# A change to a kernel

A Trainium2 kernel in raw Bass. Each change is traced through the code before it is run; then its result is given, and at the end why.

## The inputs

From the reference program:

~~~python
kernel_name = 'mk_adaln_attn_ffn_d1_seqx_r8_23c13e'
~~~

The reference program's inputs, by name, type and shape:

~~~text
x: float32 [32, 32, 256]
cond_2048: float32 [32, 256]
L0_cond_ada_w: float32 [256, 1536]
L0_cond_ada_b: float32 [1536]
L0_cond_qkv_w: float32 [256, 6144]
L0_cond_qkv_b: float32 [6144]
L0_cond_out_w: float32 [2048, 256]
L0_cond_out_b: float32 [256]
L0_cond_ffn_w1: float32 [256, 1024]
L0_cond_ffn_b1: float32 [1024]
L0_cond_ffn_w2: float32 [1024, 256]
L0_cond_ffn_b2: float32 [256]
L0_attn_Wz: float32 [256, 256]
L0_attn_bz: float32 [256]
L0_attn_Wn: float32 [256, 256]
L0_attn_bn: float32 [256]
L0_cond2_coupling: float32 [256, 256]
L0_cond2_bias: float32 [256]
L0_ffn_Wr: float32 [16, 256]
L0_ffn_br: float32 [16]
L0_ffn_W1: float32 [1024, 256]
L0_ffn_W2: float32 [256, 1024]
~~~

## The kernel

This version passes the check below. Parts that the changes do not touch are left out, as marked.

~~~python
from contextlib import ExitStack
import concourse.bass as bass
from concourse import mybir
ALU = mybir.AluOpType
ACT = mybir.ActivationFunctionType
F32 = mybir.dt.float32
F16 = mybir.dt.float16
BF16 = mybir.dt.bfloat16
I32 = mybir.dt.int32
ROOT_SEED = 0x5F3759DF
AX_X = mybir.AxisListType.X
P = 128
B, T, D = 32, 32, 256
N = B * T
KB = D // P
H, DH = 16, 128
QUAD = 4
NQUAD = H // QUAD
HALF = N // 2
NH = N // HALF
G = N // P
NB4 = P // T
MLP = 4 * D
MB = MLP // P
# ... lines 25 to 27 left out
DT, EPSILON, ALPHA, BETA, CLAMP = 0.01, 0.08, 0.7, 0.8, 20.0
UNROLL = 4
STAGE_H = (0.5 * DT, 0.5 * DT, DT, DT / 6.0)
CSCALE = 64.0
Q_UNIT = tuple(h / CSCALE for h in STAGE_H)
# ... lines 33 to 52 left out
NBANK = 5
# ... lines 54 to 66 left out
def build(nc, xtok, xT, condT, ada_w, vecs, gate_b, out_b, gate_rows, br, wqk, wv, wo, ffn_w1, ffn_w2, wzT, wnT, coupT, wrT, w1T, w2T, out):
    with ExitStack() as ctx:
        def sb(name, shape, dt=F32):
            return ctx.enter_context(nc.sbuf_tensor(name, shape, dt))
        def sem(name):
            return ctx.enter_context(nc.semaphore(name))
        bank = [ctx.enter_context(nc.psum_tensor(f"bank{i}", [P, 512], F32)) for i in range(NBANK)]
        score = ctx.enter_context(nc.psum_tensor("score", [P, 2, 512], F32))
        spare = ctx.enter_context(nc.psum_tensor("spare", [P, 512], F32))
        x_sb = sb("x_sb", [P, KB, N])
# ... lines 77 to 101 left out
        eps = sb("eps", [P, 1])
# ... lines 103 to 105 left out
        big = sb("big", [P, 2 * 4096])
# ... lines 107 to 109 left out
        drive = sb("drive", [P, KB, N])
        drive_flat = drive[:].rearrange("p k n -> p (k n)")
        ao_sb = sb("ao_sb", [P, QUAD, N])
# ... lines 113 to 125 left out
        tok_rstd = sb("tok_rstd", [P, G])
        tok_tmp = sb("tok_tmp", [P, G])
# ... lines 128 to 137 left out
        sc = sb("sc", [P, G, T])
# ... lines 139 to 144 left out
        hb = sb("hb", [P, KB])
        b2_scaled = sb("b2_scaled", [P, KB])
        bn_neg = sb("bn_neg", [P, KB])
        bn_twice = sb("bn_twice", [P, KB])
# ... lines 149 to 153 left out
        tn = sb("tn", [P, HALF])
        heads_of = (nn_[:], tn[:])
        nneg_of = (tn[:], square[:, 0])
        npos = sb("npos", [P, HALF])
        za = sb("za", [P, HALF])
# ... lines 159 to 163 left out
        h_half = big[:, 0:MB * P].rearrange("p (a n) -> p a n", a=2)
        h_pair = big[:, MB * P:2 * MB * P].bitcast(F16).rearrange("p (c m n) -> p c m n", c=2, m=MB)
        hid_pair = big[:, :].bitcast(F16).rearrange("p (m c n) -> p m c n", m=MB, c=2)
        gelu_of = (npos[:], za[:], var[:, 1], rstd[:, 0], rstd[:, 1])
        NGELU = len(gelu_of)
        EARLY, LATE = slice(0, 2 * UNROLL), slice(2 * UNROLL, T)
        NBH = B // NH
        NE, NL = NBH * 2 * UNROLL, NBH * (T - 2 * UNROLL)
# ... lines 172 to 180 stand in the diff
        scaled_eye = sb("scaled_eye", [P, P], F16)
        ps = sb("ps", [P, KB * B])
        pscaled = sb("pscaled", [P, 4, KB * B])
        q_group = sb("q_group", [P, KB, UNROLL, B])
        q_flat = q_group[:].rearrange("p k t b -> p k (t b)")
# ... lines 186 to 190 left out
        square_q = sb("square_q", [P, KB * B])
# ... lines 192 to 194 left out
        q_high = sb("q_high", [P, KB, P], F16)
        q_low = sb("q_low", [P, KB, P], F16)
# ... lines 197 to 200 left out
        dropx = ao_sb[:].rearrange("p j n -> p (j n)").bitcast(BF16)[:, 0:MLP]
# ... lines 202 to 228 left out
        dve_step = sem("dve_step")
# ... lines 230 to 232 left out
        free = [sem(f"free{i}") for i in range(NBANK)]
# ... lines 234 to 271 left out
        coup_ready = sem("coup_ready")
        x3_ready = sem("x3_ready")
        gate_in = sem("gate_in")
        z_used = sem("z_used")
        drive_high = sem("drive_high")
        drive_low = sem("drive_low")
        eye_ready = sem("eye_ready")
        tn_ready = sem("tn_ready")
# ... lines 280 to 288 stand in the diff
        seeded = sem("seeded")
        clip_ready = sem("clip_ready")
        p_scaled = sem("p_scaled")
        q_high_ready = sem("q_high_ready")
        q_low_ready = sem("q_low_ready")
        q_clipped = sem("q_clipped")
        logits_done = sem("logits_done")
        topk_step = sem("topk_step")
        dropped_ready = sem("dropped_ready")
        dropx_ready = sem("dropx_ready")
        hidden_full = sem("hidden_full")
        h_ready = sem("h_ready")
        h_high_ready = sem("h_high_ready")
        h_low_ready = sem("h_low_ready")
# ... lines 303 to 306 left out
        coupled = sem("coupled")
        p_ready = sem("p_ready")
        out_ready = sem("out_ready")
        stored = sem("stored")
        AFTER = NQUAD * USES_PER_PASS
# ... lines 312 to 315 left out
        USE_GRU = [AFTER + 3 * KB + 2 * MB, AFTER + 6 * KB + 2 * MB]
# ... lines 317 to 324 left out
        EXPAND_AT, GELU_AT, HIGH_AT = (6, 7), (9, 13), (10, 14)
        LOW_AT = {11: 0, 12: 1, 13: 2, 14: 3, 15: 4, 0: 5, 1: 6, 7: 7}
        def bank_of(use):
            return (use + (use >= AFTER)) % NBANK
        def count_of(use):
            return use // NBANK + 1 + (FIRST_USES[bank_of(use)] if use < AFTER else 0)
# ... lines 331 to 339 left out
        def mlp_arrays(t):
            t = (MLP_ORDER + tuple(range(8, 16)))[t]
            f, t = t // 4, t % 4
            if f == 0:
                half, k = t // 2, t % 2
# ... lines 345 to 353 left out
            def step(self, ins):
                ins.then_inc(self.sem, 1)
                self.n += 1
            def wait(self):
                self.eng.wait_ge(self.sem, self.base + self.n)
# ... lines 359 to 361 left out
        def _(sp):
# ... lines 363 to 375 left out
            sp.dma_start(x_sb[:], xT).then_inc(xT_loaded, 16)
            for dst, src in ((br_sb, br), (f1_sb, ffn_w1), (f2_sb, ffn_w2), (wz_sb, wzT), (wn_sb, wnT),
                             (coup_sb, coupT), (wr_sb, wrT), (w1_sb, w1T), (w2_sb, w2T)):
                sp.dma_start(dst[:], src).then_inc(late_loaded, 16)
# ... lines 380 to 403 left out
        def _(pool):
# ... lines 405 to 424 left out
            for i in range(NQUAD):
                def place_low(j):
                    if j == QUAD - 1:
                        use = (LAST_PV if i == NQUAD - 1 else USE_PV)[j - 1] + 1
                        pool.wait_ge(full[bank_of(use)], i * NPAR + count_of(use))
                    for q in range(NB4 // 2 if i == NQUAD - 1 and j == QUAD - 1 else NB4):
                        s = slice(q * T, (q + 1) * T)
                        pool.wait_ge(high_placed, i * (QUAD * NB4) + NB4 * j + q + 1)
                        nc.gpsimd.tensor_tensor(ptx[s, 1, :, s], pt[s], ptx[s, 0, :, s], ALU.subtract
                                                ).then_inc(ptx_ready, 1)
                place_low(0)
                pool.wait_ge(ptx_ready, i * (QUAD * NB4) + NB4)
                for j in range(1, QUAD):
                    place_low(j)
# ... lines 439 to 486 stand in the diff
            act.dma_start(cond_sb[:], condT).then_inc(small_loaded, 16)
            act.dma_start(adaw_sb[:, :, 0:2 * D], ada_w[:, :, 0:2 * D]).then_inc(small_loaded, 16)
            act.dma_start(vec[:], vecs).then_inc(small_loaded, 16)
            def x1_high(n):
                h = n % NH
                for k in range(KB):
                    s = slice(h * HALF, (h + 1) * HALF)
                    act.wait_ge(normed, n * KB + k + 1)
                    nc.scalar.activation(x1_pair[:, 0, k, s], drive[:, k, s], ACT.Copy).then_inc(x1_high_ready, 1)
            def weights_high(i, t):
# ... lines 497 to 500 left out
                nc.scalar.activation(pair[:, 0], w, ACT.Copy, scale=WSCALE).then_inc(w_high_ready, 1)
            act.wait_ge(eps_ready, 1)
            nc.scalar.activation(eps_log[:], eps[:], ACT.Sqrt)
            act.wait_ge(tok_var_ready, 1)
            nc.scalar.activation(tok_std[:], tok_mv[:, :, 1], ACT.Sqrt, bias=eps[:]).then_inc(tok_std_ready, 1)
            weights_high(0, 0)
            act.wait_ge(tok_shift_ready, 1)
            for g in range(G // 2, G):
                nc.scalar.activation(x_norm[:, g], x_tok[:, g], ACT.Identity, bias=tok_shift[:, g:g + 1],
                                     scale=tok_rstd[:, g:g + 1]).then_inc(late_normed, 1)
# ... lines 511 to 514 left out
            def mlp_highs(first, last):
# ... lines 516 to 522 left out
                for t in range(first, last):
                    w, high_part, _ = mlp_arrays(t)
                    nc.scalar.activation(high_part, w, ACT.Copy, scale=WSCALE).then_inc(mlp_high_ready, 1)
            act.wait_ge(ptx_cleared, 1)
            act.wait_ge(bias_ready, 3)
            for k, use in enumerate(USE_PROJ[0]):
                h, w = k // 2, k % 2
                act.wait_ge(full[bank_of(use)], 1)
                nc.scalar.activation(qk_sb[:, 0, w, 0, h * HALF:(h + 1) * HALF], bank[bank_of(use)][:], ACT.Identity,
                                     bias=head_b[:, w, 0:1]).then_inc(high_ready, 1)
                if k == 1:
                    weights_high(0, 3)
            for i in range(NQUAD):
                def high(use, dst, bias=None):
                    act.wait_ge(full[bank_of(use)], i * NPAR + count_of(use))
                    src = bank[bank_of(use)][:]
# ... lines 539 to 555 left out
                def empty_pv(j, halves=range(NH)):
                    for h in halves:
                        dst = ao_pair[:, j, 0, h * HALF:(h + 1) * HALF]
                        if j == QUAD - 1:
                            act.wait_ge(pv_full, i * NH + h + 1)
# ... lines 561 to 564 left out
                def exps(j):
                    act.wait_ge(shifted, i * QUAD + j + 1)
                    nc.scalar.activation(pe_[:], sc[:], ACT.Exp, scale=SCALE / WSCALE ** 2).then_inc(exp_ready, 1)
                def copy_scores(j, strips=NB4):
                    act.wait_ge(scores_ready, i * QUAD + j + 1)
                    for q in range(strips):
                        s = slice(q * T, (q + 1) * T)
                        nc.scalar.activation(sraw[s], s8[s, :, s], ACT.Copy).then_inc(scores_copied, 1)
                def place_high(j):
                    act.wait_ge(pt_ready, i * QUAD + j + 1)
                    for q in range(NB4):
                        s = slice(q * T, (q + 1) * T)
                        nc.scalar.activation(ptx[s, 0, :, s], pt[s], ACT.Copy).then_inc(high_placed, 1)
# ... lines 578 to 648 left out
            def empty(use, dst, func, bias=0.0, scale=1.0):
                act.wait_ge(full[bank_of(use)], count_of(use))
                nc.scalar.activation(dst, bank[bank_of(use)][:], func, bias=bias, scale=scale
                                     ).then_inc(free[bank_of(use)], 1)
            nc.scalar.activation(eps_log[:], eps[:], ACT.Sqrt)
            act.wait_ge(tok_var_ready, 1 + G // 2)
            nc.scalar.activation(tok_std[:, 0:G // 2], tok_mv[:, 0:G // 2, 1], ACT.Sqrt, bias=eps[:]).then_inc(tok_std_ready, 1)
            nc.scalar.activation(eps_gelu[:], eps[:], ACT.Gelu)
            def normalise_x2(h):
                act.wait_ge(tok_scale_ready, h + 1)
                for g in range(h * G // 2 if h else FIRST_G, (h + 1) * G // 2):
                    nc.scalar.activation(x2_norm[:, g], acc[:, g], ACT.Identity, bias=tok_shift[:, g:g + 1],
                                         scale=tok_rstd[:, g:g + 1]).then_inc(x2_normed, 1)
            def empty_x2(h):
                for k in range(KB):
                    use = USE_X2[h] + k
                    act.wait_ge(full[bank_of(use)], count_of(use))
                    nc.scalar.activation(x3[:, k, h * HALF:(h + 1) * HALF], bank[bank_of(use)][:], ACT.Copy
                                         ).then_inc(free[bank_of(use)], 1)
            normalise_x2(0)
            empty_x2(0)
            x1_high(NH)
            for h in range(NH):
                for m in range(MB):
                    n = h * MB + m
                    if n == MB:
                        normalise_x2(1)
                        mlp_highs(8, 11)
                        x1_high(NH + 1)
                        empty_x2(1)
                        mlp_highs(11, 16)
                    if n >= NGELU:
                        act.wait_ge(hid_low_ready, n - NGELU + 1)
                    use = USE_F1[h][m]
                    empty(use, gelu_of[n % NGELU], ACT.Gelu, bias=v_("ffn_b1", m), scale=1.0 / WSCALE)
# ... lines 684 to 697 stand in the diff
                                     ).then_inc(gate_in, 1)
                nc.scalar.activation(nn_of[n % 2][:, cols], src[:, cols], ACT.Relu, bias=bn_twice[:, ob:ob + 1], scale=2.0
                                     ).then_inc(ready, 1)
                act.wait_ge(gate_in, piece + 1)
                nc.scalar.activation(nneg_of[n % 2][:, cols], nneg_of[n % 2][:, cols], ACT.Tanh, scale=-0.5
                                     ).then_inc(tn_ready, 1)
            def gate_tanh(n, cols, ob, ready):
                nc.scalar.activation(tz_of[n % 2][:, cols], bank[bank_of(USE_GRU[n // KB] + 2 * ob + 1)][:, cols], ACT.Tanh,
                                     bias=hb[:, ob:ob + 1], scale=0.5).then_inc(ready, 1)
            def wait_product(use):
                act.wait_ge(full[bank_of(use)], count_of(use))
            every = slice(0, HALF)
            for ob in range(KB):
                use = USE_GRU[0] + 2 * ob
                wait_product(use)
                relu_pair(ob, ob, every, ob, bank[bank_of(use)], free[bank_of(use)])
                wait_product(use + 1)
# ... lines 715 to 746 stand in the diff
            def gelu(half):
                nc.scalar.activation(h_half[:, half], bank[half][:], ACT.Gelu, scale=1.0 / WSCALE).then_inc(h_ready, 1)
            def expand(half):
                blocks = slice(half * NBLK // 2, (half + 1) * NBLK // 2)
                nc.scalar.activation(dropx[:, half * MLP // 2:(half + 1) * MLP // 2].rearrange("p (c r) -> p c r", c=NBLK // 2),
                                     dropped[:, blocks].unsqueeze(2).broadcast_to([P, NBLK // 2, MLP // NBLK]), ACT.Copy
                                     ).then_inc(dropx_ready, 1)
# ... lines 754 to 798 stand in the diff
            def mm(dst, lhsT, rhs, start, stop, **kw):
                return nc.tensor.matmul(dst, lhsT, rhs, start=start, stop=stop, **kw)
            def parts3(dst, a, b):
                return sum3(dst, ((a, b),))
            def sum3(dst, operands, start=True, stop=True):
# ... lines 804 to 814 left out
            def unread(dst, count):
                for _ in range(count):
# ... lines 817 to 855 left out
            for h in range(NH):
                uses = USE_PROJ[0][2 * h:2 * h + 2]
                s = slice(h * HALF, (h + 1) * HALF)
                for use in uses:
                    pe.wait_ge(free[bank_of(use)], 1)
# ... lines 861 to 876 left out
            def attention_pass(i, last):
                def fill(use):
                    pe.wait_ge(free[bank_of(use)], i * NPAR + count_of(use))
                    return bank[bank_of(use)]
                def taken(use):
                    pe.wait_ge(free[bank_of(use)], i * NPAR + count_of(use) + 1)
                def project(j):
                    pe.wait_ge(split_ready, i * NSPLIT + SPLIT_ORDER.index(("qk", j)) + 1)
# ... lines 885 to 906 left out
                def values(*gs):
                    if gs[0] == 0:
                        pe.wait_ge(split_ready, i * NSPLIT + SPLIT_ORDER.index(("v", 1)) + 1)
# ... lines 910 to 915 left out
                def mix(j):
# ... lines 917 to 921 left out
                    for h in range(NH):
                        dst = score[:, h] if late else fill(use_pv[j] + h)
                        for g in range(4 * h, 4 * h + 4):
                            at = dst[:, (g % 4) * P:(g % 4 + 1) * P]
# ... lines 926 to 929 left out
                    for h in range(NH):
                        dst = score[:, h] if late else bank[bank_of(use_pv[j] + h)]
                        for g in range(4 * h, 4 * h + 4):
                            done = mm(dst[:, (g % 4) * P:(g % 4 + 1) * P], v_sb[:, g, 0, j * DH:(j + 1) * DH], ptx[:, 1, g],
                                      False, g % 4 == 3, skip_group_check=True)
                        if late:
                            done.then_inc(pv_full, 1)
                        else:
                            done.then_inc(full[bank_of(use_pv[j] + h)], 2 if j == QUAD - 2 else 1)
                def out_project(pair, c, js):
# ... lines 940 to 961 left out
                    for g in (2 * c, 2 * c + 1):
                        for n, j in enumerate(js):
                            at, begin = dst[:, g % 2 * D:(g % 2 + 1) * D], first and n == 0 and g % 2 == 0
# ... lines 965 to 967 left out
                            done = mm(at, lo, wo_pair[:, 0, j], False, end and n == len(js) - 1, skip_group_check=True)
# ... lines 969 to 1061 left out
            def output_layer(h):
                dst = [fill(USE_F2[h] + ob) for ob in range(KB)]
                def part(m, ob, c):
                    at = slice(m * D + ob * P, m * D + (ob + 1) * P)
# ... lines 1066 to 1148 left out
            def second_layer(part):
                m, ob, c = part // 6, part % 6 // 3, part % 3
                at = m * D + ob * P
# ... lines 1152 to 1239 left out
        def _(dve):
# ... lines 1241 to 1245 left out
            def mod(c, k, h):
                nb = HALF // T
# ... lines 1248 to 1441 left out
            for i in range(NQUAD):
                own.n, own.base = 0, i * STEPS + start
                last = i == NQUAD - 1
                def low(use, hi, lo, bias=None, uses=1):
# ... lines 1446 to 1631 left out
            def hidden_low(h, m):
# ... lines 1633 to 1635 left out
                V.tensor_tensor(lo, gelu_of[n % NGELU], hi, ALU.subtract).then_inc(hid_low_ready, 1)
# ... lines 1637 to 1663 left out
            def wait_full(use):
                dve.wait_ge(full[bank_of(use)], count_of(use))
            def residual(h):
                s = slice(h * HALF, (h + 1) * HALF)
                dve.wait_ge(ada2_ready, 7)
                for ob in range(KB):
# ... lines 1670 to 1672 left out
                    dve.wait_ge(free[bank_of(USE_X2[h] + ob)], count_of(USE_X2[h] + ob) + 1)
                    V.scalar_tensor_tensor(tok(tmp), tok(bank[bank_of(use)][:]), b2_scaled[:, ob:ob + 1], mod(GATE2, ob, h),
                                           ALU.add, ALU.mult).then_inc(free[bank_of(use)], 1)
                    dve.wait_ge(free[bank_of(use)], count_of(use) + 1)
                    V.tensor_tensor(x3[:, ob, s], x3[:, ob, s], tmp, ALU.add).then_inc(x3_ready, 1)
            def min_gru(n, nn_in, tz_in):
                at = slice(0, HALF)
# ... lines 1680 to 1695 left out
                V.scalar_tensor_tensor(drive[:, n, at], twice, 0.25, x_sb[:, n, at], ALU.mult, ALU.add
                                       ).then_inc(z_used, 1)
            def early_gru(ob):
                z, cand, pos, quarter, keep, state = (early_store[:, ob, w] for w in range(6))
                dve.wait_ge(early_gate, 3 * ob + 1)
                own.step(V.tensor_scalar(quarter, z, 1.0, 0.25, ALU.add, ALU.mult))
                own.step(V.tensor_scalar(keep, z, -0.5, 0.5, ALU.mult, ALU.add))
                dve.wait_ge(early_gate, 3 * ob + 3)
                own.step(V.scalar_tensor_tensor(pos, cand, 0.0, pos, ALU.min, ALU.add))
                own.wait()
                own.step(V.scalar_tensor_tensor(cand, pos, 1.0, quarter, ALU.add, ALU.mult))
                own.wait()
                keep0, cand0 = (ap.rearrange("p (b t) -> p b t", b=NBH)[:, :, 0:1] for ap in (keep, cand))
                own.step(V.scalar_tensor_tensor(cand0, keep0, 0.5, cand0, ALU.mult, ALU.add))
                own.wait()
                own.step(V.memset(keep0, 0.0))
                own.wait()
                own.step(V.tensor_tensor_scan(state, keep, cand, 0.0, ALU.mult, ALU.add))
                own.wait()
# ... lines 1715 to 1727 stand in the diff
                h, ob = n // KB, n % KB
                at = slice(ob * B + h * (B // NH), ob * B + (h + 1) * (B // NH))
                dve.wait_ge(drive_high, highs)
                V.scalar_tensor_tensor(drive_pair[:, 1, times, at],
                                       drive[:, ob, h * HALF:(h + 1) * HALF].rearrange("p (b t) -> p t b", t=T)[:, times],
# ... lines 1733 to 1738 stand in the diff
            own.step(V.tensor_scalar(c2_shifted[:], v_("c2_b"), PSHIFT, None, ALU.subtract))
            own.wait()
            for m in range(4, MB):
                hidden_low(0, m)
            heads_taken(3)
# ... lines 1744 to 1751 left out
            own.step(V.tensor_scalar(coup_rest[:], coup_sb[:], CSCALE, None, ALU.mult))
            own.wait()
            own.step(V.tensor_copy(coup_parts[0][:], coup_rest[:]))
            own.wait()
            own.step(V.tensor_tensor(coup_parts[1][:], coup_rest[:], coup_parts[0][:], ALU.subtract))
# ... lines 1757 to 1762 stand in the diff
                hidden_low(1, m)
                mlp_lows(m + MB)
            dve.wait_ge(hid_low_ready, NH * MB)
            for n in range(KB):
                use = USE_GRU[0] + 2 * n
                min_gru(n, emptied(use), emptied(use + 1))
                dve.wait_ge(z_used, n + 1)
            drive_lows(0, 1)
            drive_lows(1, 2)
            residual(1)
            V.tensor_scalar(q_group[:, :, UNROLL - 1], cub[:].rearrange("p (k b) -> p k b", k=KB), CLAMP / Q_UNIT[3],
# ... lines 1774 to 1779 stand in the diff
            dve.wait_ge(seeded, 1)
            V.tensor_scalar(score[:, 0, 0:KB * B], cond_flat, PSHIFT, -CSCALE, ALU.subtract, ALU.mult).then_inc(lin_ready, 1)
            drive_lows(3, 4, EARLY)
            H1, H2, H6 = STAGE_H[0], STAGE_H[2], STAGE_H[3]
# ... lines 1784 to 1791 left out
            def low(t, s):
                dve.wait_ge(th32_ready, 4 * t + s + 1)
                V.tensor_tensor(thlo[:], th32[:], th16[:], ALU.subtract).then_inc(lo_ready, 1)
            def low_and_cubic(t, s):
                low(t, s)
                dve.wait_ge(square_ready, 3 * t + s)
                stt(kb(cub[:]), kb(square_q[:]), cubic_shift(s) * STAGE_H[s - 1] / 3.0, q_of(s), ALU.add, ALU.mult
                    ).then_inc(cub_ready, 1)
            def cubic_shift(s):
                return -3.0 - 3.0 * OWN_Q[s] / STAGE_H[s]
            def q_of(s):
                return kb(score[:, (s - 1) % 2, 0:KB * B])
            def top_k(n, step):
                if step == 0:
# ... lines 1806 to 1812 stand in the diff
                        ins = V.match_replace(lgr[:], top8[:], lg[:], -BIG)
                    else:
                        V.tensor_scalar(dropped[:], lgr[:, 0:NBLK], -BIG, DROP, ALU.not_equal, ALU.mult
                                        ).then_inc(dropped_ready, 1)
# ... lines 1817 to 1829 stand in the diff
                if part != 0:
                    ins.then_inc(h_low_ready, 1)
            def put_out(g, ob):
                if ob == 0:
                    dve.wait_ge(out_full, g + 3)
                V.scalar_tensor_tensor(osb[:, ob, g * P:(g + 1) * P].rearrange("p (t b) -> p t b", b=B),
# ... lines 1836 to 1845 stand in the diff
                    if at in LOW_AT:
                        split_h(n, LOW_AT[at], slot)
                elif at == 5:
                    top_k(n, slot + 2)
                elif slot == 0:
                    return
                elif at in (2, 3):
                    split_q(n, at - 2)
                elif at in (9, 10) and n >= 2:
                    put_out(n - 2, at - 9)
                elif at in LOW_AT:
                    split_h(n, LOW_AT[at])
            def clip_q(t):
                dve.wait_ge(coupled, 4 * t)
                if t % UNROLL == 1:
                    dve.wait_ge(logits_done, t // UNROLL + 1)
                    dve.wait_ge(q_low_ready, KB * (t // UNROLL + 1))
# ... lines 1863 to 1869 stand in the diff
                q0, q1, q2, q3 = q_group[:, :, (t - 1) % UNROLL], q_of(1), q_of(2), q_of(3)
                i, at = t // UNROLL, 4 * (t % UNROLL)
                lined, added = [None] * 3, [None]
                def line(n, q, unit, row, out=None):
                    if lined[n] is None:
                        dve.wait_ge(p_scaled, 4 * t + n + 1)
                        src = pscaled[:, n]
                    else:
                        dve.wait_ge(dve_step, lined[n])
                        src = lin[:, n]
                    scale = row * unit / Q_UNIT[n + 1]
                    if out is None:
                        lined[n] = mark(stt(kb(lin[:, n]), q, scale, kb(src), ALU.mult, ALU.add))
                    else:
                        stt(kb(out), q, scale, kb(src), ALU.mult, ALU.add).then_inc(lin_ready, 1)
                def add_p(q, unit, row):
                    if added[0] is None:
                        dve.wait_ge(p_scaled, 4 * t + 4)
                        src = pscaled[:, 3]
                    else:
                        dve.wait_ge(dve_step, added[0])
                        src = pacc[:]
# ... lines 1892 to 1894 left out
                dve.wait_ge(q_clipped, t + 1)
                squared = mark(stt(kb(sq[:]), q0, cubic_unit, q0, ALU.mult, ALU.mult))
                group_work(i, at, 0)
                dve.wait_ge(dve_step, squared)
# ... lines 1899 to 1911 left out
                dve.wait_ge(dve_step, added[0])
# ... lines 1913 to 1917 left out
                dve.wait_ge(dve_step, added[0])
# ... lines 1919 to 1923 left out
                if t < T - 1:
                    dve.wait_ge(dve_step, added[0])
                    bounds = CSCALE * (CLAMP + PSHIFT), -CSCALE * (CLAMP - PSHIFT)
                    V.tensor_scalar(ps[:], pacc[:], *bounds, ALU.min, ALU.max).then_inc(p_ready, 1)
                    V.tensor_scalar(score[:, 0, 0:KB * B], pacc[:], *bounds, ALU.min, ALU.max).then_inc(lin_ready, 1)
# ... lines 1929 to 1984 left out
~~~

## The check

Each version is built for the chip and then run in the instruction-level simulator with its race detector on. The run must end, and the outputs must be finite and agree with the reference within bounds. A version can fail by a data race, a semaphore race, a deadlock, NaN or inf, wrong values, a read of memory that it has not written, or a refusal by the build. The simulator fills memory that was never written with NaN and refuses most reads of bytes that still belong to an earlier tile.

## Change 1, to the kernel above

~~~diff
--- before.py
+++ after.py
@@ -172,9 +172,10 @@
         parts_at = 2 * MB * P
         early_store = big[:, parts_at:parts_at + KB * 6 * NE].rearrange("p (k w n) -> p k w n", k=KB, w=6)
         parts_at += KB * 6 * NE
-        late_store = big[:, parts_at:parts_at + KB * 4 * NL].rearrange("p (k w n) -> p k w n", k=KB, w=4)
-        carry = sc[:, 0:KB, 0:NBH]
+        SPAN = T - 2 * UNROLL + 1
+        late_store = big[:, parts_at:parts_at + KB * 5 * NBH * SPAN].rearrange("p (k w b t) -> p k w b t", k=KB, w=5, b=NBH)
         half_bn = tok_tmp[:, 0:KB]
+        one_half, one_quarter = tok_tmp[:, KB:KB + 1], tok_tmp[:, KB + 1:KB + 2]
         drive_pair = sb("drive_pair", [P, 2, T, KB * B], F16)
         adaw_late = drive_pair[:].rearrange("p c t n -> p (c t n)").bitcast(F32)[:, 0:KB * 3 * D].rearrange("p (k n) -> p k n", k=KB)
         c2_shifted = sb("c2_shifted", [P, KB])
@@ -280,9 +281,7 @@
         early_full = sem("early_full")
         early_gate = sem("early_gate")
         late_tanh = sem("late_tanh")
-        late_ready = sem("late_ready")
-        late_scanned = sem("late_scanned")
-        late_split = sem("late_split")
+        late_linear = sem("late_linear")
         square_ready = sem("square_ready")
         cub_ready = sem("cub_ready")
         lin_ready = sem("lin_ready")
@@ -439,48 +438,6 @@
                 if i < NQUAD - 1:
                     pool.wait_ge(ptx_ready, i * (QUAD * NB4) + QUAD * NB4)
             pool.wait_ge(ptx_ready, NQUAD * QUAD * NB4)
-            def steps_of(ob):
-                return late_store[:, ob].rearrange("p w (b t) -> p w b t", b=NBH)
-            def later_steps(ap, ob):
-                return ap[:, ob, HALF:N].rearrange("p (b t) -> p b t", t=T)[:, :, LATE]
-            def late_terms(ob):
-                z, cand, pos, keep = (late_store[:, ob, w] for w in range(4))
-                use = USE_GRU[1] + ob
-                pool.wait_ge(free[bank_of(use)], count_of(use) + 1)
-                own.step(nc.gpsimd.tensor_scalar(keep, z, -0.5, 0.5, ALU.mult, ALU.add))
-                own.wait()
-                own.step(nc.gpsimd.tensor_scalar(z, z, 1.0, 0.25, ALU.add, ALU.mult))
-                pool.wait_ge(late_tanh, ob + 1)
-                own.step(nc.gpsimd.tensor_scalar(cand, cand, 0.0, 1.0, ALU.min, ALU.add))
-                use = USE_GRU[1] + 3 - ob
-                pool.wait_ge(free[bank_of(use)], count_of(use) + 1)
-                own.wait()
-                own.step(nc.gpsimd.tensor_tensor(cand, cand, pos, ALU.add))
-                own.wait()
-                own.step(nc.gpsimd.tensor_tensor(cand, cand, z, ALU.mult))
-                pool.wait_ge(z_used, KB + ob + 1)
-                _, cand, _, keep = (steps_of(ob)[:, w, :, 0] for w in range(4))
-                state = early_store[:, ob, 5].rearrange("p (b t) -> p b t", b=NBH)[:, :, 2 * UNROLL - 1]
-                own.step(nc.gpsimd.tensor_tensor(carry[:, ob], keep, state, ALU.mult))
-                own.wait()
-                own.step(nc.gpsimd.tensor_tensor(cand, cand, carry[:, ob], ALU.add))
-                own.wait()
-                nc.gpsimd.memset(keep, 0.0).then_inc(late_ready, 1)
-            def late_pair(ob):
-                at = slice(ob * B + NBH, (ob + 1) * B)
-                high, low = (drive_pair[:, c, LATE, at].rearrange("p t b -> p b t") for c in range(2))
-                shifted_drive = steps_of(ob)[:, 0]
-                pool.wait_ge(late_scanned, 4 * (ob + 1))
-                own.step(nc.gpsimd.tensor_tensor(later_steps(drive, ob), steps_of(ob)[:, 2], later_steps(x_sb, ob), ALU.add))
-                own.wait()
-                own.step(nc.gpsimd.tensor_scalar(shifted_drive, later_steps(drive, ob), c2_shifted[:, ob:ob + 1], None, ALU.add))
-                own.step(nc.gpsimd.tensor_scalar(high, later_steps(drive, ob), c2_shifted[:, ob:ob + 1], None, ALU.add))
-                own.wait()
-                nc.gpsimd.tensor_tensor(low, shifted_drive, high, ALU.subtract).then_inc(late_split, 1)
-            for ob in range(KB):
-                late_terms(ob)
-            for ob in range(KB):
-                late_pair(ob)
         @block.scalar
         def _(act):
             own = Own(act, act_step)
@@ -684,14 +641,14 @@
                     act.wait_ge(free[bank_of(use)], count_of(use) + 1)
                     nc.scalar.activation(hid_pair[:, m, 0, h * HALF:(h + 1) * HALF], gelu_of[n % NGELU], ACT.Copy
                                          ).then_inc(hid_high_ready, 1)
-            act.wait_ge(coup_ready, 4)
+            act.wait_ge(coup_ready, 6)
             act.wait_ge(hid_low_ready, NH * MB - 3)
-            def drive_bias(n, used, times=slice(0, T)):
+            def drive_bias(n, used, times=slice(0, T), bs=slice(0, B // NH)):
                 h, ob = n // KB, n % KB
-                nb = B // NH
+                at = ob * B + h * B // NH
                 act.wait_ge(z_used, used)
-                nc.scalar.activation(drive_pair[:, 0, times, ob * B + h * nb:ob * B + (h + 1) * nb],
-                                     drive[:, ob, h * HALF:(h + 1) * HALF].rearrange("p (b t) -> p t b", t=T)[:, times],
+                nc.scalar.activation(drive_pair[:, 0, times, at + bs.start:at + bs.stop],
+                                     drive[:, ob, h * HALF:(h + 1) * HALF].rearrange("p (b t) -> p t b", t=T)[:, times, bs],
                                      ACT.Identity, bias=c2_shifted[:, ob:ob + 1]).then_inc(drive_high, 1)
             def relu_pair(n, piece, cols, ob, src, ready):
                 nc.scalar.activation(nneg_of[n % 2][:, cols], src[:, cols], ACT.Relu, bias=bn_neg[:, ob:ob + 1], scale=-1.0
@@ -715,32 +672,53 @@
                 gate_tanh(ob, every, ob, free[bank_of(use + 1)])
             drive_bias(0, 1)
             drive_bias(1, 2)
-            def gate_values(ob, z_in, n_in, out, z_done, tanh_done, n_done):
-                nc.scalar.activation(out[:, 0], z_in, ACT.Tanh, bias=hb[:, ob:ob + 1], scale=0.5).then_inc(z_done, 1)
-                if n_done is not early_gate:
-                    wait_product(USE_GRU[1] + 3 - ob)
-                nc.scalar.activation(out[:, 1], n_in, ACT.Tanh, bias=half_bn[:, ob:ob + 1], scale=0.5).then_inc(tanh_done, 1)
-                nc.scalar.activation(out[:, 2], n_in, ACT.Relu, bias=bn_twice[:, ob:ob + 1], scale=2.0).then_inc(n_done, 1)
+            def gate_z(ob, z_in, out, done):
+                nc.scalar.activation(out, z_in, ACT.Tanh, bias=hb[:, ob:ob + 1], scale=0.5).then_inc(done, 1)
+            def gate_n(ob, n_in, tanh_out, relu_out, tanh_done, relu_done):
+                nc.scalar.activation(tanh_out, n_in, ACT.Tanh, bias=half_bn[:, ob:ob + 1], scale=0.5).then_inc(tanh_done, 1)
+                nc.scalar.activation(relu_out, n_in, ACT.Relu, bias=bn_twice[:, ob:ob + 1], scale=2.0).then_inc(relu_done, 1)
             def early_gates(ob):
                 src = (spare, score[:, 0])[ob]
                 act.wait_ge(early_full, ob + 1)
-                gate_values(ob, src[:, NE:2 * NE], src[:, 0:NE], early_store[:, ob], early_gate, early_gate, early_gate)
-            def late_gates(ob, both=True):
-                z_use, n_use = USE_GRU[1] + ob, USE_GRU[1] + 3 - ob
-                wait_product(z_use)
-                gate_values(ob, bank[bank_of(z_use)][:, 0:NL], bank[bank_of(n_use)][:, 0:NL], late_store[:, ob],
-                            free[bank_of(z_use)], late_tanh, free[bank_of(n_use)])
+                gate_z(ob, src[:, NE:2 * NE], early_store[:, ob, 0], early_gate)
+                gate_n(ob, src[:, 0:NE], early_store[:, ob, 1], early_store[:, ob, 2], early_gate, early_gate)
+            def late_part(ob, w):
+                return late_store[:, ob, w, :, 1:SPAN]
+            def late_product(use):
+                wait_product(use)
+                return bank[bank_of(use)][:, 0:NL].rearrange("p (b t) -> p b t", b=NBH)
+            def late_z(ob):
+                use = USE_GRU[1] + ob
+                gate_z(ob, late_product(use), late_part(ob, 0), free[bank_of(use)])
+            def late_tangent(ob):
+                use = USE_GRU[1] + 3 - ob
+                nc.scalar.activation(late_part(ob, 1), late_product(use), ACT.Tanh, bias=half_bn[:, ob:ob + 1], scale=0.5
+                                     ).then_inc(late_tanh, 1)
+            def late_relu(ob):
+                use = USE_GRU[1] + 3 - ob
+                nc.scalar.activation(late_part(ob, 2), late_product(use), ACT.Relu, bias=bn_twice[:, ob:ob + 1], scale=2.0
+                                     ).then_inc(free[bank_of(use)], 1)
+            def late_quarter(ob):
+                use = USE_GRU[1] + ob
+                act.wait_ge(free[bank_of(use)], count_of(use) + 1)
+                nc.scalar.activation(late_part(ob, 4), late_part(ob, 0), ACT.Identity, bias=one_quarter, scale=0.25
+                                     ).then_inc(late_linear, 1)
+            def late_keep(ob):
+                nc.scalar.activation(late_part(ob, 3), late_part(ob, 0), ACT.Identity, bias=one_half, scale=-0.5
+                                     ).then_inc(late_linear, 1)
             early_gates(0)
             early_gates(1)
-            late_gates(0)
+            late_z(0)
+            late_tangent(0)
+            late_relu(0)
             drive_bias(2, 3, EARLY)
+            late_z(1)
             drive_bias(3, 4, EARLY)
             def tanh_of(src, unit):
                 nc.scalar.activation(th16[:].rearrange("p (k b) -> p k b", k=KB), src, ACT.Tanh, scale=unit).then_inc(th16_ready, 1)
                 nc.scalar.activation(th32[:].rearrange("p (k b) -> p k b", k=KB), src, ACT.Tanh, scale=unit).then_inc(th32_ready, 1)
             act.wait_ge(q_clipped, 1)
             tanh_of(q_group[:, :, UNROLL - 1], Q_UNIT[3])
-            late_gates(1)
             ROWS = recovery_rows()
             def scale_p(j):
                 nc.scalar.activation(pscaled[:, j], ps[:], ACT.Copy, scale=ROWS[j + 1][0]).then_inc(p_scaled, 1)
@@ -754,45 +732,85 @@
             def high_half(half):
                 nc.scalar.activation(h_pair[:, 0, 4 * half:4 * half + 4].rearrange("p m n -> p (m n)"), h_half[:, half],
                                      ACT.Copy).then_inc(h_high_ready, 1)
-            with act.Fori(0, T // UNROLL) as i:
-                for u, s in ((u, s) for u in range(UNROLL) for s in range(4)):
-                    n = 4 * u + s
-                    if s == 0:
-                        act.wait_ge(p_ready, i * UNROLL + u + 1)
-                        for j in range(4):
-                            scale_p(j)
-                    if n == 1:
-                        act.wait_ge(q_clipped, i * UNROLL + 1)
-                        nc.scalar.activation(q_high[:], q_flat, ACT.Copy, scale=Q_UNIT[3]).then_inc(q_high_ready, 1)
-                    if n in EXPAND_AT:
-                        act.wait_ge(dropped_ready, i + 1)
-                        expand(EXPAND_AT.index(n))
-                    if n in GELU_AT:
-                        half = GELU_AT.index(n)
-                        act.wait_ge(hidden_full, i * 2 + half + 1)
-                        gelu(half)
-                    if n in HIGH_AT:
-                        half = HIGH_AT.index(n)
-                        act.wait_ge(h_ready, i * 2 + half + 1)
-                        high_half(half)
-                    if s == 3:
-                        act.wait_ge(q_clipped, i * UNROLL + u + 2)
-                        tanh_of(q_group[:, :, u], Q_UNIT[3])
+            front, back = slice(0, NBH // 2), slice(NBH // 2, NBH)
+            def first_round(n):
+                if n == 0:
+                    late_quarter(0)
+                elif n == 1:
+                    late_tangent(1)
+                elif n == 2:
+                    late_relu(1)
+                elif n == 3:
+                    late_keep(0)
+                elif n == 4:
+                    late_quarter(1)
+                elif n == 5:
+                    late_keep(1)
+                elif n in EXPAND_AT:
+                    half = EXPAND_AT.index(n)
+                    nc.scalar.activation(dropx[:, half:half + 1], eps[:], ACT.Copy).then_inc(dropx_ready, 1)
+                elif n == 10:
+                    drive_bias(2, 5, LATE, front)
+                elif n == 11:
+                    drive_bias(2, 6, LATE, back)
+            def group_round(i, n):
+                if n == 1:
+                    act.wait_ge(q_clipped, i * UNROLL + 1)
+                    nc.scalar.activation(q_high[:], q_flat, ACT.Copy, scale=Q_UNIT[3]).then_inc(q_high_ready, 1)
+                if n in EXPAND_AT:
+                    act.wait_ge(dropped_ready, i)
+                    expand(EXPAND_AT.index(n))
+                if n in GELU_AT:
+                    half = GELU_AT.index(n)
+                    act.wait_ge(hidden_full, i * 2 + half + 1)
+                    gelu(half)
+                if n in HIGH_AT:
+                    half = HIGH_AT.index(n)
+                    act.wait_ge(h_ready, i * 2 + half - 1)
+                    high_half(half)
+            def stage(i, n):
+                u, s = n // 4, n % 4
+                if s == 3:
+                    act.wait_ge(q_clipped, i * UNROLL + u + 2)
+                    tanh_of(q_group[:, :, u], Q_UNIT[3])
+                else:
+                    act.wait_ge(coupled, i * (4 * UNROLL) + n + 1)
+                    src = score[:, n % 2, 0:KB * B]
+                    tanh_of(src.rearrange("p (k b) -> p k b", k=KB), Q_UNIT[s])
+                    nc.scalar.activation(square_q[:], src, ACT.Square, scale=Q_UNIT[s] * (STAGE_H[s] / 3.0) ** 0.5
+                                         ).then_inc(square_ready, 1)
+            def scale_all(i, u):
+                act.wait_ge(p_ready, i * UNROLL + u + 1)
+                for j in range(4):
+                    scale_p(j)
+            for i in range(2):
+                for n in range(4 * UNROLL):
+                    if n % 4 == 0:
+                        scale_all(i, n // 4)
+                    if i == 0:
+                        first_round(n)
                     else:
-                        act.wait_ge(coupled, i * (4 * UNROLL) + n + 1)
-                        src = score[:, n % 2, 0:KB * B]
-                        tanh_of(src.rearrange("p (k b) -> p k b", k=KB), Q_UNIT[s])
-                        nc.scalar.activation(square_q[:], src, ACT.Square, scale=Q_UNIT[s] * (STAGE_H[s] / 3.0) ** 0.5
-                                             ).then_inc(square_ready, 1)
+                        group_round(i, n)
+                        if n == 7:
+                            drive_bias(3, 7, LATE, front)
+                        elif n == 8:
+                            drive_bias(3, 8, LATE, back)
+                    stage(i, n)
+            with act.Fori(2, T // UNROLL) as i:
+                for n in range(4 * UNROLL):
+                    if n % 4 == 0:
+                        scale_all(i, n // 4)
+                    group_round(i, n)
+                    stage(i, n)
             act.wait_ge(q_clipped, T + 1)
             nc.scalar.activation(q_high[:], q_flat, ACT.Copy, scale=Q_UNIT[3]).then_inc(q_high_ready, 1)
-            act.wait_ge(dropped_ready, T // UNROLL + 1)
+            act.wait_ge(dropped_ready, T // UNROLL)
             for half in range(2):
                 expand(half)
             for half in range(2):
                 act.wait_ge(hidden_full, 2 * (T // UNROLL) + half + 1)
                 gelu(half)
-                act.wait_ge(h_ready, 2 * (T // UNROLL) + half + 1)
+                act.wait_ge(h_ready, 2 * (T // UNROLL) + half - 1)
                 high_half(half)
         @block.tensor
         def _(pe):
@@ -1715,13 +1733,43 @@
                 early_steps = (ap[:, ob, HALF:N].rearrange("p (b t) -> p b t", t=T)[:, :, EARLY] for ap in (drive, x_sb))
                 early_drive, early_x = early_steps
                 V.tensor_tensor(early_drive, state.rearrange("p (b t) -> p b t", b=NBH), early_x, ALU.add).then_inc(z_used, 1)
-            def late_scan(piece):
-                ob, part = piece // 4, piece % 4
-                cols = slice(part * NL // 4, (part + 1) * NL // 4)
-                if part == 0:
-                    dve.wait_ge(late_ready, ob + 1)
-                V.tensor_tensor_scan(late_store[:, ob, 2, cols], late_store[:, ob, 3, cols], late_store[:, ob, 1, cols], 0.0,
-                                     ALU.mult, ALU.add).then_inc(late_scanned, 1)
+                own.step(V.tensor_copy(late_store[:, ob, 1, :, 0],
+                                       state.rearrange("p (b t) -> p b t", b=NBH)[:, :, 2 * UNROLL - 1]))
+            def half_of(ob, w, half):
+                return late_store[:, ob, w, half * NBH // 2:(half + 1) * NBH // 2, 1:SPAN]
+            def late_sum(ob, half):
+                dve.wait_ge(late_tanh, ob + 1)
+                use = USE_GRU[1] + 3 - ob
+                dve.wait_ge(free[bank_of(use)], count_of(use) + 1)
+                own.step(V.scalar_tensor_tensor(half_of(ob, 2, half), half_of(ob, 1, half), 0.0, half_of(ob, 2, half),
+                                                ALU.min, ALU.add))
+                return own.n
+            def late_product(ob, half, summed):
+                dve.wait_ge(dve_step, summed)
+                dve.wait_ge(late_linear, 2 * ob + 1)
+                own.step(V.scalar_tensor_tensor(half_of(ob, 1, half), half_of(ob, 2, half), 1.0, half_of(ob, 4, half),
+                                                ALU.add, ALU.mult))
+                return own.n
+            def late_scan(ob, part, ready):
+                bs = slice(part * NBH // 4, (part + 1) * NBH // 4)
+                dve.wait_ge(dve_step, ready)
+                dve.wait_ge(late_linear, 2 * ob + 2)
+                out, keep, terms = (late_store[:, ob, w, bs].rearrange("p b t -> p (b t)") for w in (2, 3, 1))
+                own.step(V.tensor_tensor_scan(out, keep, terms, 0.0, ALU.mult, ALU.add))
+                return own.n
+            def late_drive(ob, half, scanned):
+                dve.wait_ge(dve_step, scanned)
+                bs = slice(half * NBH // 2, (half + 1) * NBH // 2)
+                at, src = (ap[:, ob, HALF:N].rearrange("p (b t) -> p b t", t=T)[:, bs, LATE] for ap in (drive, x_sb))
+                V.tensor_tensor(at, half_of(ob, 2, half), src, ALU.add).then_inc(z_used, 1)
+            def late_low(ob, half):
+                at = slice(ob * B + NBH + half * NBH // 2, ob * B + NBH + (half + 1) * NBH // 2)
+                bs = slice(half * NBH // 2, (half + 1) * NBH // 2)
+                dve.wait_ge(drive_high, 5 + 2 * ob + half)
+                V.scalar_tensor_tensor(drive_pair[:, 1, LATE, at],
+                                       drive[:, ob, HALF:N].rearrange("p (b t) -> p t b", t=T)[:, LATE, bs],
+                                       c2_shifted[:, ob:ob + 1], drive_pair[:, 0, LATE, at], ALU.add, ALU.subtract
+                                       ).then_inc(drive_low, 1)
             def emptied(use):
                 return free[bank_of(use)], count_of(use) + 1
             def drive_lows(n, highs, times=slice(0, T)):
@@ -1733,6 +1781,9 @@
                                        c2_shifted[:, ob:ob + 1], drive_pair[:, 0, times, at], ALU.add, ALU.subtract
                                        ).then_inc(drive_low, 1)
             own.step(V.memset(q_group[:], 0.0))
+            own.step(V.memset(q_high[:], 0.0))
+            own.step(V.memset(q_low[:, 1], 0.0))
+            V.memset(q_low[:, 0], 0.0).then_inc(q_low_ready, 1)
             cond_flat = cond_sb[:].rearrange("p k b -> p (k b)")
             V.tensor_scalar(ps[:], cond_flat, PSHIFT, -CSCALE, ALU.subtract, ALU.mult).then_inc(p_ready, 1)
             own.step(V.tensor_scalar(cub[:], cond_flat, 1.0 / Q_UNIT[3], None, ALU.mult))
@@ -1757,6 +1808,8 @@
             own.wait()
             V.tensor_scalar(bn_neg[:], v_("bn"), -1.0, None, ALU.mult).then_inc(coup_ready, 1)
             V.tensor_scalar(bn_twice[:], v_("bn"), 2.0, None, ALU.mult).then_inc(coup_ready, 1)
+            V.memset(one_half, 0.5).then_inc(coup_ready, 1)
+            V.memset(one_quarter, 0.25).then_inc(coup_ready, 1)
             V.tensor_scalar(half_bn, v_("bn"), 0.5, None, ALU.mult).then_inc(coup_ready, 1)
             V.tensor_scalar(hb[:], v_("bz"), 0.5, None, ALU.mult).then_inc(coup_ready, 1)
             for m in range(MB):
@@ -1774,6 +1827,9 @@
                             -CLAMP / Q_UNIT[3], ALU.min, ALU.max).then_inc(q_clipped, 1)
             for m in range(MB):
                 V.memset(tok_shift[:, m:m + 1], 0.0).then_inc(h_low_ready, 1)
+            for m in range(3):
+                V.memset(tok_rstd[:, m:m + 1], 0.0).then_inc(h_low_ready, 1)
+            own.step(V.memset(late_store[:, :, 3, :, 0], 0.0))
             for ob in range(KB):
                 early_gru(ob)
             drive_lows(2, 3, EARLY)
@@ -1806,7 +1862,7 @@
                     dve.wait_ge(logits_done, n + 1)
                     ins = stt(lg[:, 0:NBLK], spare[:, 0:NBLK], Q_UNIT[3], br_sb[:], ALU.mult, ALU.add)
                 else:
-                    dve.wait_ge(topk_step, 3 * n + step)
+                    dve.wait_ge(topk_step, 3 * (n - 1) + step)
                     if step == 1:
                         ins = V.max(top8[:], lg[:])
                     elif step == 2:
@@ -1817,13 +1873,11 @@
                         return
                 ins.then_inc(topk_step, 1)
             def split_h(n, m, part=None):
-                if n == 0:
+                if n == 1 and m > 4:
                     return
-                if n == 1 and m == 4:
-                    dve.wait_ge(late_split, KB)
                 count = MB * n + (m + 4 if m < 5 else m - 4)
                 if part != 1 and count > 3:
-                    dve.wait_ge(h_high_ready, 2 * ((count - 4) // MB) + (count - 4) % MB // 4 + 1)
+                    dve.wait_ge(h_high_ready, 2 * ((count - 4) // MB) + (count - 4) % MB // 4 - 1)
                 a, b = (0, P) if part is None else (part * P // 2, (part + 1) * P // 2)
                 ins = V.tensor_tensor(h_pair[:, 1, m, a:b], h_half[:, m // 4, m % 4 * P + a:m % 4 * P + b],
                                       h_pair[:, 0, m, a:b], ALU.subtract)
@@ -1836,10 +1890,45 @@
                                        bank[2 + ob][:, 0:P].rearrange("p (t b) -> p t b", b=B), 1.0 / WSCALE,
                                        drive[:, ob].rearrange("p (b t) -> p t b", t=T)[:, g * UNROLL:(g + 1) * UNROLL],
                                        ALU.mult, ALU.add).then_inc(out_ready, 1)
+            done = {}
+            def first_round(at):
+                if at in (0, 1):
+                    done["sum", 0, at] = late_sum(0, at)
+                elif at in (2, 3):
+                    done["term", 0, at - 2] = late_product(0, at - 2, done["sum", 0, at - 2])
+                    if at == 3:
+                        use = USE_GRU[1] + 2
+                        dve.wait_ge(free[bank_of(use)], count_of(use) + 1)
+                        V.memset(q_low[:, 1, 0:1], 0.0).then_inc(q_low_ready, 1)
+                elif at in (4, 5, 6, 7):
+                    done["scan", 0, at - 4] = late_scan(0, at - 4, done["term", 0, (at - 4) // 2])
+                    if at == 7:
+                        done["sum", 1, 0] = late_sum(1, 0)
+                elif at in (8, 9):
+                    late_drive(0, at - 8, done["scan", 0, 2 * (at - 8) + 1])
+                elif at == 10:
+                    done["sum", 1, 1] = late_sum(1, 1)
+                elif at in (11, 12):
+                    done["term", 1, at - 11] = late_product(1, at - 11, done["sum", 1, at - 11])
+                elif at in (13, 14):
+                    late_low(0, at - 13)
+                elif at == 15:
+                    done["scan", 1, 0] = late_scan(1, 0, done["term", 1, 0])
+                    done["scan", 1, 1] = late_scan(1, 1, done["term", 1, 0])
+            def second_round(at):
+                if at in (0, 1):
+                    done["scan", 1, 2 + at] = late_scan(1, 2 + at, done["term", 1, 1])
+                elif at in (6, 7):
+                    late_drive(1, at - 6, done["scan", 1, 2 * (at - 6) + 1])
+                elif at in (9, 10):
+                    late_low(1, at - 9)
             def group_work(n, at, slot):
-                if n == 0 and slot == 1 and 6 <= at <= 13:
-                    late_scan(at - 6)
+                if n == 0:
+                    if slot:
+                        first_round(at)
                     return
+                if n == 1 and slot:
+                    second_round(at)
                 if at == 4:
                     top_k(n, slot)
                 elif at % 4 == 0:
@@ -1863,7 +1952,7 @@
                 V.tensor_scalar(q_group[:, :, (t - 1) % UNROLL], kb(score[:, 1, 0:KB * B]), CLAMP / Q_UNIT[3], -CLAMP / Q_UNIT[3],
                                 ALU.min, ALU.max).then_inc(q_clipped, 1)
             def split_q(n, k):
-                dve.wait_ge(q_high_ready, n + 1)
+                dve.wait_ge(q_high_ready, n)
                 stt(q_low[:, k], q_flat[:, k], Q_UNIT[3], q_high[:, k], ALU.mult, ALU.subtract).then_inc(q_low_ready, 1)
             cubic_unit = CSCALE * Q_UNIT[3] ** 3 / 3.0
             for t in range(T):
~~~

### Trace

1. Hunks in order.
 - Setup: `carry` goes. `late_store` becomes [KB, 5, NBH, SPAN] inside `big`. `one_half` and `one_quarter` take `tok_tmp` columns 2 and 3.
 - Semaphores: `late_ready`, `late_scanned` and `late_split` go, `late_linear` arrives.
 - Pool: `late_terms` and `late_pair` are removed.
 - ACT, before the loop: `coup_ready` is awaited at 6, `drive_bias` gains `bs`, and the gates are split into pieces.
 - ACT loop: rounds 0 and 1 are unrolled and `Fori` starts at 2. Group 0 loses its q_high copy, expand, gelu and high_half.
 - DVE: late sum, product, scan, drive and low are added. `q_high` and `q_low` are zeroed, three more `h_low_ready` increments are added, and the counts in `top_k`, `split_h` and `split_q` move by one group.

2. Space in `big`. NH = 2, NBH = 16, NE = 16*8 = 128, NL = 384, SPAN = 25. `parts_at` = 2048, then 2*6*128 = 1536 gives 3584, then 2*5*16*25 = 4000 gives 7584 of 8192 floats. `hid_pair` covers all of `big`, so could `V.memset(late_store[:, :, 3, :, 0], 0.0)` hit hidden data that PE still reads? It follows `residual(1)`, which uses both second-half output banks after their `full`. The last read of `hid_pair` is over by then. ACT's writes come after the GRU products, later still on PE.

3. Constants. `one_half` and `one_quarter` add two `coup_ready` increments before `half_bn` and `hb`. The printed ones are bn_neg, bn_twice, two memsets, half_bn and hb: six, equal to the new wait. Columns 2 and 3 lie beside `half_bn` in an 8-column tensor, so nothing overlaps.

4. Late gates. ACT runs `late_z(0)`, `late_tangent(0)`, `late_relu(0)` and `late_z(1)` before the loop. Rounds n = 0..5 run quarter(0), tangent(1), relu(1), keep(0), quarter(1), keep(1). `late_linear` therefore goes 1 = quarter 0, 2 = keep 0, 3 = quarter 1, 4 = keep 1. DVE waits `2 * ob + 1` for a product and `2 * ob + 2` for a scan, which match. `late_quarter` waits on `free` of the z use before rereading z on ACT. `late_sum` waits `late_tanh` at ob+1 and relu's `free`.

5. The scan. Each block of 25 starts with keep 0 (the memset) and term = `state[..., 7]` from the `tensor_copy` in `early_gru`. The output at column 0 is that state, and step 8 then gets keep*state + term. keep = 0.5-0.5z, quarter = 0.25z+0.25, term = (sum+1)*quarter: the `early_gru` formulas. A scan covers 4 blocks of 25, which are contiguous, so the rearrange merges. Every column read has a writer: 0 by DVE, 1 to 24 by ACT or the product. Columns 0 of w = 0, 2 and 4 are not read before being written.

6. DVE waits on itself: `return own.n`, then `dve.wait_ge(dve_step, summed)`. Is `own.base` zero here? `Own.wait` adds `self.base`, and the attention loop sets base to `i * STEPS + start`. A nonzero base at this point would make these waits too weak. The lines after that loop, and `mark`, are left out. This stays open as a risk. The order among pieces is otherwise right: product(0,0) waits sum(0,0), scans 0 and 1 use half 0's term, scans 2 and 3 half 1's, and each drive half waits the second scan of its half.

7. Drive. `z_used` is 4 after `early_gru`. `late_drive(0, 0)` at 8 gives 5, at 9 gives 6. ACT waits 5 at n = 10 and 6 at n = 11. In group 1, DVE at 6 and 7 gives 7 and 8; ACT waits them at n = 7 and 8. `drive_high` is 4 before the loop and then 5, 6, 7, 8. `late_low` waits 5 and 6 at 13 and 14, and 7 and 8 at 9 and 10 of group 1. Neither engine waits for a later item of the other.

8. Who reads late `drive_pair`? Steps 8 and up belong to groups 2 and later. The old guard was `late_split` before `split_h(1, 4)`. Now all lows are written by DVE before that same split at 15 of group 1, and each low waited for ACT's high. ScalarE and VectorE queues are strict FIFO in the Trainium skill's PSUM page, and later DVE increments that PE consumes come after these writes. Extra `drive_low` increments come from DVE alone, after the first four.

9. Group 0's hidden layer. PE is unchanged and needs two `q_low_ready` increments. One comes from the early memset of `q_low[:, 0]`, one at 3 of round 0 from `V.memset(q_low[:, 1, 0:1], 0.0)`. `q_high` is zeroed before both, so the operands are written. The second waits for `late_relu(1)`, issued by ACT at n = 2 ahead of the stage that DVE needs next, so no cycle arises. `clip_q(1)` wants 2, already issued. In group 1, `q_high_ready` is 1 and `split_q` waits n = 1. Whether PE waits on `q_high_ready` itself is in lines left out.

10. Expand. The fake `dropx_ready` increments arrive at n = 6 and 7, after `late_relu(1)`, so hidden banks are free of gate readers on ACT. Is `dropx` finite? It is the first 1024 16-bit words of `ao_sb`, where `ao_pair` high parts appear to sit. A finite f16 pattern has exponent below 31, so read as bf16 its exponent cannot be all ones: no NaN or inf. The hidden result of group 0 is read by nobody, since gelu starts at i = 1. Group 1's real expand waits `dropped_ready` 1, from `top_k(1)`, which waits `logits_done` 2.

11. h counts. Fakes are 8 + 3 = 11; group 1 skips m > 4 and does five, giving 16 = 2*8. `h_high_ready` for n = 1, m = 0: count 12, so 2*1+0-1 = 1. For m = 4: count 16, so 2+1-1 = 2. For n = 2, m = 5: count 17, so 2+1-1 = 2. ACT's `h_ready` waits at i = 1 are 1 and 2. The final ones are 15 and 16, and gelu has by then run 7*2 times plus the tail's own. `topk_step` at 3*(n-1)+step and the final `dropped_ready` of 8 agree (n = 1..8). A PE wait on `h_ready` or `h_high_ready` would hang; those lines are left out, while the printed chain reaches PE through `h_low_ready`, and `dropx_ready` follows the previous gelu on ACT.

12. `tok_rstd` memsets. ACT read it in `normalise_x2(1)`, as it read `tok_shift`; both reads precede the hidden layer whose results `residual(1)` consumed. That is ordered.

13. Weighing. No fault follows from the printed lines. The riskiest new access is `late_scan` reading ACT's keep and DVE's term, closed by `dve.wait_ge(late_linear, 2 * ob + 2)` with the `dve_step` wait. What remains is the unseen PE waits (a hang) and `own.base` (a race). The counts are compensated consistently everywhere they can be checked, so a pass is the forecast.

Verdict before the run: it passes the check (chance of passing: 77 in 100).

### Result

The version failed with a data race.

~~~text
RaceCondition: Single-core race (core 0)
READ(ao_sb) without proper synchronization with prior op WRITE(ao_sb) which is Activation instruction #438, but this READ is only synchronized with Activation instructions through #437.
Prior Instruction I-1045 : ACT Activation out=[dt.bfloat16@ao_sb_set+1:[[8192, 128], [1, 1]]] in=[dt.float32@eps_set:[[1, 128], [1, 1]], 0, 1, 0] func=ActivationFunctionType.Copy  update:S[dropx_ready]++1
Current Instruction I-3185 :  PE Matmult wait:S[dropx_ready]>=R[PE_tmp_3182] out=[dt.float32@bank0_set:[[512, 128], [1, 128]]] in=[dt.bfloat16@ident_set:[[128, 128], [1, 128]], dt.bfloat16@ao_sb_set:[[8192, 128], [1, 128]]] start_tensor_calc=False stop_tensor_calc=True tile_size=(128, 128) tile_position=(0, 0) 
~~~

## Trying a fix

PE Matmult I-3185 reads 128 bf16 columns of `ao_sb` from column 0. The unordered write, ACT I-1045 (Activation #438), is a one-column Copy of `eps` to `ao_sb_set+1`; the read is ordered only through #437. `dropx` aliases the start of `ao_sb`, and change 1's `dropx[:, half:half + 1]` puts both stand-in writes there: half 0 at column 0 for n = 6, half 1 at column 1 for n = 7. The real `expand` puts half 1 at column MLP // 2 = 512. PE likely starts half 0's blocks after one `dropx_ready` increment, so the second write can meet them. Each stand-in must touch only its own half. Making PE wait longer would alter every group. Another stand-in, `q_low[:, 1, 0:1]`, already lies in the half its increment announces.

~~~diff
--- before.py
+++ after.py
@@ -749,5 +749,6 @@
                 elif n in EXPAND_AT:
                     half = EXPAND_AT.index(n)
-                    nc.scalar.activation(dropx[:, half:half + 1], eps[:], ACT.Copy).then_inc(dropx_ready, 1)
+                    nc.scalar.activation(dropx[:, half * MLP // 2:half * MLP // 2 + 1], eps[:], ACT.Copy
+                                         ).then_inc(dropx_ready, 1)
                 elif n == 10:
                     drive_bias(2, 5, LATE, front)
~~~

Half 0's stand-in stays at column 0 and half 1's moves to column 512, the layout of `expand`, so a read of the first 512 columns no longer meets the second write. Counts, order and space stay as they were. Group 1's `expand` is still ordered behind group 0's reads through `dropped_ready` and `logits_done`, if PE issues them in that order. The main risk is a later fault in unseen PE waits on `h_ready`, or in the shifted h counts. Chance of passing: 81 in 100.

The patched version produced NaN or inf.

~~~text
NonfiniteError: ao_sb has 25 nan elements, 0.152587890625%
~~~

### A second try, on top of the first

The race at column 1 is gone; the first patch was right for it but fell short, and a fault the race hid now shows. 25 elements at 0.152587890625% means 25 of 16384 = 128 x 128: one block the size of I-3185's `ao_sb` operand. In group 0, change 1 replaced `expand`, which wrote all MLP = 1024 columns of `dropx`, by two one-column copies. The other 1022 columns keep older bits of `ao_sb`, read as BF16; step 10's claim that these are finite f16 patterns is refuted. That the rate suits low halves of fp32 words makes such contents likely. The result is unused, but its operand must be finite. Each stand-in must therefore write its whole half before its `dropx_ready` increment, as `expand` did; `eps` broadcast over MLP // 2 columns supplies that.

~~~diff
--- before.py
+++ after.py
@@ -749,5 +749,5 @@
                 elif n in EXPAND_AT:
                     half = EXPAND_AT.index(n)
-                    nc.scalar.activation(dropx[:, half * MLP // 2:half * MLP // 2 + 1], eps[:], ACT.Copy
+                    nc.scalar.activation(dropx[:, half * MLP // 2:(half + 1) * MLP // 2], eps[:].broadcast_to([P, MLP // 2]), ACT.Copy
                                          ).then_inc(dropx_ready, 1)
                 elif n == 10:
~~~

Both halves of `dropx` now hold a finite value before PE reads them, whatever `ao_sb` held. The writes cover the bytes the old group 0 `expand` covered, at the same rounds, and no count changes. The wider write drops the old wait on `dropped_ready`, so it leans on ACT's earlier `coupled` waits against older readers. Other risks are the broadcast's acceptance by the build, stale `h_pair` operands, and the unseen PE waits; these weigh moderately. Chance of passing: 80 in 100.

The patched version passed the check.

The run confirms that full-half writes remove the NaN operand and that no further fault shows in the simulator; the patched version was not run on a chip. It does not confirm what `ao_sb` held. The patch cures both faults and adds no wait, but gives up the one-column copies of group 0. "The wider write drops the old wait on `dropped_ready`" is false: change 1 had already dropped it there.

## Why change 1 failed

The deciding rule for the race is that a read and a write of the same bytes must be ordered one after the other; the message shows PE's read ordered only through #437, and the write at column 1 is #438. A `dropx_ready` increment covers the half it announces and nothing of the next one. Before the change group 0's `expand` kept to this: each call filled its own half before its increment.

The NaN has a second rule. The check asks that a matmul's operand be finite where it is read, even when nobody uses the result, and a count cannot supply that. The old `expand` also protected this, since it overwrote every column with finite values.

On a chip PE could see either value in column 1. ACT never applies gelu to group 0, its first wait being `hidden_full` 3, so the value seems to be thrown away. Likely only the checker objects; not run.

The trace in hindsight. Step 10 went wrong twice. It took up the fake increments, "The fake `dropx_ready` increments arrive at n = 6 and 7", but treated the Copy as a bare signal and never located its output. Setting `dropx[:, half:half + 1]` beside the slice in the printed `expand` shows the second write inside the half already announced. That comparison needed no PE line; that PE reads half 0 without waiting for the second write rests on lines left out, and the message shows it.

It did ask whether `dropx` is finite, and answered from where the high parts "appear to sit". `ao_sb` is an F32 tensor whose last writers are not all printed, so the answer was a guess, and the second run contradicts it. Writing the full halves would have made the question needless.

Step 13's "No fault follows from the printed lines" falls with step 10. It ranked a hang at unseen PE waits and a race through `own.base` as the remaining risks, and `late_scan` as the riskiest new access; neither message reports any of these, and the patched version passed with them as they were. Its statement that counts were compensated does hold on recount (16 for the `h_low_ready` increments, 15 and 16 for the tail's `h_ready` waits), but counts say nothing about which bytes an increment covers or what they hold.

To carry over. Where a change replaces a producer by a stand-in that keeps a semaphore count, compute the bytes the stand-in writes at each index. Check that none lie in a region which an earlier increment already released to a reader, unless the write is ordered after that read, and, for this check, that every value the reader takes is finite when it is read.
